# A change to a kernel

A Trainium2 kernel in Tile for eight cores. Each change is traced through the code before it is run; then its result is given, and at the end why.

## The inputs

From the reference program:

~~~python
kernel_name = 'mk_conv_seq_d2_conv_nchw512_r2_19dfc5'
~~~

The reference program's inputs, by name, type and shape, before any split over the cores:

~~~text
x: bfloat16 [16, 256, 32, 32]
L0_conv_gn_w: bfloat16 [256]
L0_conv_gn_b: bfloat16 [256]
L0_conv_qkv_w: bfloat16 [768, 256]
L0_conv_qkv_b: bfloat16 [768]
L0_conv_proj_w: bfloat16 [256, 256]
L0_conv_proj_b: bfloat16 [256]
L1_conv_router_w: bfloat16 [8, 256]
L1_conv_router_b: bfloat16 [8]
L1_conv_w1: bfloat16 [8, 64, 256, 1, 1]
L1_conv_w2: bfloat16 [8, 64, 64, 3, 3]
L1_conv_w3: bfloat16 [8, 256, 64, 1, 1]
L1_conv_g1: bfloat16 [64]
L1_conv_b1: bfloat16 [64]
L1_conv_m1: bfloat16 [64]
L1_conv_v1: bfloat16 [64]
L1_conv_g2: bfloat16 [64]
L1_conv_b2: bfloat16 [64]
L1_conv_m2: bfloat16 [64]
L1_conv_v2: bfloat16 [64]
L1_conv_g3: bfloat16 [256]
L1_conv_b3: bfloat16 [256]
L1_conv_m3: bfloat16 [256]
L1_conv_v3: bfloat16 [256]
~~~

## The kernel

This version passes the check below.

~~~python
import numpy as np
from concourse import mybir, bass
from concourse.libnrt import (PhysicalAddress, get_dma_mask_from_physical,
                              logical_to_physical_core_id)
DT = mybir.dt.bfloat16
F32 = mybir.dt.float32
ALU = mybir.AluOpType
ACT = mybir.ActivationFunctionType
ET = mybir.EngineType
def input_shard_spec():
    return {"x": (("core_a", "core_b", "hbm"), None, None, None)}
def phys_of(logical, node):
    return PhysicalAddress.from_phys(
        logical_to_physical_core_id(logical, node, trn_type="TRN2"), node_id=node)
class Kern:
    def __init__(self, tc, ins, outs):
        self.tc, self.nc, self.ins, self.out = tc, tc.nc, ins, outs[0]
    def evac(self, eng, out, in_, bias=None, relu=False, accum=None):
        nc = self.nc
        if eng == "a":
            func = ACT.Relu if relu else (ACT.Identity if bias is not None else ACT.Copy)
            kw = {}
            if bias is not None:
                kw["bias"] = bias
            if accum is not None:
                kw["accum_out"] = accum
            nc.scalar.activation(out, in_, func, **kw)
        else:
            if bias is None:
                nc.vector.tensor_copy(out, in_)
            elif relu:
                nc.vector.tensor_scalar(out, in_, bias, 0.0, ALU.add, ALU.max)
            elif accum is not None:
                nc.vector.tensor_scalar(out, in_, bias, None, ALU.add, ALU.add, accum_out=accum)
            else:
                nc.vector.tensor_scalar(out, in_, bias, None, ALU.add)
    def setup(self):
        nc, ins, cp = self.nc, self.ins, self.const
        x = ins["x"]
        self.x = [cp.tile([128, 2, 1024], DT, name=f"x{i}") for i in range(2)]
        for t in range(2):
            nc.sync.dma_start(out=self.x[0][:, t], in_=x[0, t * 128:(t + 1) * 128].rearrange("p h w -> p (h w)"))
        eye = nc.inline_tensor(np.eye(128, dtype=np.float32), name="c_eye")
        d64 = (np.arange(128)[:, None] % 64 == np.arange(128)[None, :] % 64).astype(np.float32)
        bd = (np.arange(128)[:, None] // 8 == np.arange(128)[None, :] // 8).astype(np.float32) / 8.0
        d64t = nc.inline_tensor(d64, name="c_d64")
        bdt = nc.inline_tensor(bd, name="c_bd")
        self.ident = cp.tile([128, 128], DT, name="ident")
        self.d64 = cp.tile([128, 128], DT, name="d64")
        self.bd = cp.tile([128, 128], F32, name="bd")
        nc.gpsimd.dma_start(self.ident[:], eye[:])
        nc.gpsimd.dma_start(self.d64[:], d64t[:])
        va = cp.tile([16, 128], DT, name="va")
        vb = cp.tile([64, 128], DT, name="vb")
        qw = cp.tile([128, 6, 256], DT, name="qw")
        nc.scalar.dma_start(out=qw[:], in_=ins["L0_conv_qkv_w"].rearrange("(k p) c -> p k c", p=128))
        nc.scalar.dma_start(out=va[0:2], in_=ins["L0_conv_gn_w"].rearrange("(k c) -> k c", c=128))
        nc.scalar.dma_start(out=va[2:4], in_=ins["L0_conv_gn_b"].rearrange("(k c) -> k c", c=128))
        nc.scalar.dma_start(out=va[4:10], in_=ins["L0_conv_qkv_b"].rearrange("(k c) -> k c", c=128))
        nc.scalar.dma_start(out=va[10:12], in_=ins["L0_conv_proj_b"].rearrange("(k c) -> k c", c=128))
        nc.sync.dma_start(out=self.bd[:], in_=bdt[:])
        nc.sync.dma_start(out=self.x[1][:], in_=x[1].rearrange("(t p) h w -> p t (h w)", p=128))
        pw = cp.tile([128, 2, 256], DT, name="pw")
        nc.sync.dma_start(out=pw[:], in_=ins["L0_conv_proj_w"].rearrange("(k p) c -> p k c", p=128))
        r = 0
        for n in ("g3", "b3", "m3", "v3"):
            nc.sync.dma_start(out=vb[r:r + 2], in_=ins["L1_conv_" + n].rearrange("(k c) -> k c", c=128))
            r += 2
        for n in ("g1", "b1", "m1", "v1", "g2", "b2", "m2", "v2"):
            for h in range(2):
                nc.sync.dma_start(out=vb[r:r + 1, h * 64:(h + 1) * 64], in_=ins["L1_conv_" + n].rearrange("(k c) -> k c", k=1))
            r += 1
        for t in range(2):
            nc.sync.dma_start(out=vb[r:r + 8], in_=ins["L1_conv_router_w"][:, t * 128:(t + 1) * 128])
            r += 8
        nvb = r
        self.rb = cp.tile([1, 8], DT, name="rb")
        nc.sync.dma_start(out=self.rb[:], in_=ins["L1_conv_router_b"].rearrange("(k c) -> k c", k=1))
        w1r = cp.tile([128, 4, 256], DT, name="w1r")
        w2r = cp.tile([128, 4, 576], DT, name="w2r")
        w3r = cp.tile([128, 8, 2, 64], DT, name="w3r")
        nc.sync.dma_start(out=w1r[:], in_=ins["L1_conv_w1"].rearrange("(k e) o i a b -> (e o) k (i a b)", e=2))
        nc.sync.dma_start(out=w2r[:], in_=ins["L1_conv_w2"].rearrange("(k e) o i a b -> (e o) k (i a b)", e=2))
        for t in range(2):
            nc.sync.dma_start(out=w3r[:, :, t], in_=ins["L1_conv_w3"][:, t * 128:(t + 1) * 128].rearrange("e p i a b -> p e (i a b)"))
        self.onesf = cp.tile([128, 128], F32, name="onesf")
        nc.gpsimd.memset(self.onesf[:], 1.0)
        self.onesb = cp.tile([1, 128], DT, name="onesb")
        nc.gpsimd.memset(self.onesb[:], 1.0)
        self.mhalf = cp.tile([128, 8], F32, name="mhalf")
        nc.gpsimd.memset(self.mhalf[:], -0.5)
        wT_ps = [self.psS.tile([128, 1024], DT, name="S", tag="S") for _ in range(2)]
        self.wT = [cp.tile([128, 768], DT, name=f"wT{t}") for t in range(2)]
        for t in range(2):
            for k in (0, 2, 1, 3, 4, 5):
                nc.tensor.transpose(wT_ps[t][:, k * 128:(k + 1) * 128], qw[:, k, t * 128:(t + 1) * 128], self.ident[:])
            self.evac("a", self.wT[t][:], wT_ps[t][:, 0:768])
        va_ps = self.psM.tile([128, 16], DT, name="M", tag="M")
        nc.tensor.transpose(va_ps[:, 0:12], va[0:12], self.ident[0:12, 0:12])
        self.vA = cp.tile([128, 12], F32, name="vA")
        self.evac("v", self.vA[:], va_ps[:, 0:12])
        self.late = (pw, vb, nvb, w1r, w2r, w3r)
    def setup_late(self):
        nc, cp = self.nc, self.const
        pw, vb, nvb, w1r, w2r, w3r = self.late
        pps = self.psM.tile([128, 2, 256], DT, name="M", tag="M")
        self.pT = cp.tile([128, 2, 256], DT, name="pT")
        for t in range(2):
            for k in range(2):
                nc.tensor.transpose(pps[:, t, k * 128:(k + 1) * 128], pw[:, k, t * 128:(t + 1) * 128], self.ident[:])
        self.evac("v", self.pT[:], pps[:])
        yield
        vps = self.psM.tile([128, 64], DT, name="M", tag="M")
        nc.tensor.transpose(vps[:, 0:nvb], vb[0:nvb], self.ident[0:nvb, 0:nvb])
        vB = cp.tile([128, 64], F32, name="vB")
        self.evac("v", vB[:, 0:nvb], vps[:, 0:nvb])
        yield
        self.rwT = cp.tile([128, 16], F32, name="rwT")
        nc.gpsimd.tensor_scalar(self.rwT[:], vB[:, 16:32], 1.0 / 1024.0, 0.0, ALU.mult, ALU.add)
        gv = cp.tile([128, 4, 4], F32, name="gv")
        for i in range(4):
            nc.gpsimd.tensor_copy(gv[:, i, 0:2], vB[:, 2 * i:2 * i + 2])
            nc.gpsimd.tensor_copy(gv[:, i, 2:3], vB[:, 8 + i:9 + i])
            nc.gpsimd.tensor_copy(gv[:, i, 3:4], vB[:, 12 + i:13 + i])
        sc = cp.tile([128, 4], F32, name="bnsc")
        self.bnt = cp.tile([128, 4], F32, name="bnt")
        nc.gpsimd.tensor_scalar(sc[:], gv[:, 3], 1.0, 1e-5, ALU.mult, ALU.add)
        nc.gpsimd.tensor_tensor(sc[:], sc[:], self.mhalf[:, 0:4], ALU.pow)
        nc.gpsimd.tensor_mul(sc[:], sc[:], gv[:, 0])
        nc.gpsimd.tensor_mul(self.bnt[:], sc[:], gv[:, 2])
        nc.gpsimd.tensor_sub(self.bnt[:], gv[:, 1], self.bnt[:])
        yield
        self.w1 = cp.tile([128, 4, 256], DT, name="w1")
        self.w2 = cp.tile([128, 4, 9, 64], DT, name="w2")
        nc.vector.tensor_scalar(self.w1[:], w1r[:], sc[:, 2:3], None, ALU.mult)
        yield
        for k in range(4):
            nc.vector.tensor_scalar(self.w2[:, k], w2r[:, k].rearrange("p (i t) -> p t i", t=9), sc[:, 3:4], None, ALU.mult)
            yield
        w3s = cp.tile([128, 2, 8, 64], DT, name="w3s")
        for t in range(2):
            nc.vector.tensor_scalar(w3s[:, t], w3r[:, :, t], sc[:, t:t + 1], None, ALU.mult)
        yield
        self.w3T = cp.tile([128, 4, 256], DT, name="w3T")
        for k in range(4):
            ps = self.psM.tile([128, 2, 128], DT, name="M", tag="M")
            for t in range(2):
                nc.tensor.transpose(ps[:, t], w3s[:, t, 2 * k:2 * k + 2], self.ident[:])
            self.evac("v", self.w3T[:, k].rearrange("p (t o) -> p t o", t=2), ps[:])
            yield
        self.h1 = [cp.tile([128, 34 * 34 + 8], DT, name=f"h1_{i}") for i in range(2)]
        for i in range(2):
            nc.gpsimd.memset(self.h1[i][:], 0.0)
        yield
    def gn(self, img):
        nc, wp = self.nc, self.work
        x = self.x[img]
        st = wp.tile([128, 2, 2, 6], F32, name="gnst")
        mv = wp.tile([128, 2, 2], F32, name="gnmv")
        for t in range(2):
            for c in range(2):
                nc.vector.bn_stats(st[:, t, c], x[:, t, c * 512:(c + 1) * 512])
            yield
        for t in range(2):
            nc.vector.bn_aggr(mv[:, t], st[:, t])
        m2 = wp.tile([128, 2], F32, name="gnm2")
        nc.vector.tensor_mul(m2[:], mv[:, :, 0], mv[:, :, 0])
        nc.vector.tensor_add(mv[:, :, 1], mv[:, :, 1], m2[:])
        gps = self.psM.tile([128, 2, 2], F32, name="M", tag="M")
        nc.tensor.matmul(gps[:], self.bd[:], mv[:], start=True, stop=True)
        yield
        g = wp.tile([128, 2, 2], F32, name="gng")
        nc.vector.tensor_copy(g[:], gps[:])
        var = wp.tile([128, 2], F32, name="gnvar")
        nc.vector.tensor_mul(var[:], g[:, :, 0], g[:, :, 0])
        nc.vector.tensor_sub(var[:], g[:, :, 1], var[:])
        nc.vector.tensor_scalar(var[:], var[:], 0.0, 1e-5, ALU.max, ALU.add)
        nc.gpsimd.tensor_tensor(var[:], var[:], self.mhalf[:, 0:2], ALU.pow)
        scl = wp.tile([128, 2], F32, name="gnscl")
        sh = wp.tile([128, 2], F32, name="gnsh")
        nc.vector.tensor_mul(scl[:], var[:], self.vA[:, 0:2])
        nc.vector.tensor_mul(sh[:], g[:, :, 0], scl[:])
        nc.vector.tensor_sub(sh[:], self.vA[:, 2:4], sh[:])
        self.xn[img] = xn = wp.tile([128, 2, 1024], DT, name="xn", bufs=2)
        for t in range(2):
            nc.vector.tensor_scalar(xn[:, t], x[:, t], scl[:, t:t + 1], sh[:, t:t + 1], ALU.mult, ALU.add)
            yield
    def qkv(self, img, first):
        nc, wp = self.nc, self.work
        xn = self.xn[img]
        self.q[img] = q = wp.tile([128, 2, 1024], DT, name="q", bufs=2)
        self.k[img] = k = wp.tile([128, 2, 1024], DT, name="k", bufs=2)
        self.v[img] = v = wp.tile([128, 8, 4, 65], DT, name="v", bufs=2)
        nc.gpsimd.memset(v[:, :, :, 64:65], 1.0)
        n = 0
        def proj(dst, oc, mh):
            nonlocal n
            ps = self.psM.tile([128, 512], F32, name="M", tag="M")
            for t in range(2):
                nc.tensor.matmul(ps[:], self.wT[t][:, oc * 128:(oc + 1) * 128], xn[:, t, mh * 512:(mh + 1) * 512],
                                 start=(t == 0), stop=(t == 1))
            self.evac("a" if first and n % 2 else "v", dst[:, oc % 2, mh * 512:(mh + 1) * 512], ps[:],
                      bias=self.vA[:, 4 + oc:5 + oc])
            n += 1
        def vproj(j):
            ps = self.psM.tile([128, 2, 256], F32, name="M", tag="M")
            for i in range(2):
                for t in range(2):
                    nc.tensor.matmul(ps[:, i], xn[:, t, (j + i) * 128:(j + i + 1) * 128], self.wT[t][:, 512:768],
                                     start=(t == 0), stop=(t == 1))
            self.evac("v", v[:, j:j + 2, :, 0:64], ps[:].rearrange("p j (h d) -> p j h d", h=4))
        proj(q, 0, 0)
        proj(k, 2, 0)
        yield
        proj(k, 2, 1)
        yield
        for j in (0, 2, 4, 6):
            vproj(j)
            yield
        proj(q, 1, 0)
        proj(k, 3, 0)
        yield
        proj(k, 3, 1)
        yield
        proj(q, 0, 1)
        yield
        proj(q, 1, 1)
        yield
    def attn_S(self, img, hp, mh, j):
        nc = self.nc
        S = self.psS.tile([128, 2, 512], F32, name="S", tag="S")
        q, k = self.q[img], self.k[img]
        for h in range(2):
            r = slice(h * 64, h * 64 + 64)
            nc.tensor.matmul(S[:, h], k[r, hp, j * 128:(j + 1) * 128], q[r, hp, mh * 512:(mh + 1) * 512],
                             start=True, stop=True)
        P = self.pP.tile([128, 2, 512], DT, name="P")
        nc.scalar.activation(P[:], S[:], ACT.Exp, scale=0.125)
        return P
    def attn_AV(self, img, hp, mh, j, P):
        nc = self.nc
        if j == 0:
            self.av = self.psA.tile([128, 2, 512], F32, name="A", tag="A")
        v = self.v[img]
        for h in range(2):
            for mt in range(4):
                nc.tensor.matmul(self.av[:, h, mt * 65:mt * 65 + 65], P[:, h, mt * 128:(mt + 1) * 128],
                                 v[:, j, hp * 2 + h], start=(j == 0 and mt == 0), stop=(j == 7 and mt == 3))
    def attn_fin(self, img, hp, mh):
        nc, wp = self.nc, self.work
        av = self.av[:, :, 0:260].rearrange("p h (m d) -> p h m d", d=65)
        den = wp.tile([128, 2, 4, 1], F32, name="den", bufs=2)
        nc.vector.reciprocal(den[:], av[:, :, :, 64:65])
        on = wp.tile([128, 4, 2, 64], DT, name="on", bufs=2)
        for h in range(2):
            nc.vector.tensor_tensor(on[:, :, h], av[:, h, :, 0:64], den[:, h].to_broadcast([128, 4, 64]), ALU.mult)
        tp = self.psM.tile([128, 512], DT, name="M", tag="M")
        for mt in range(4):
            nc.tensor.transpose(tp[:, mt * 128:(mt + 1) * 128], on[:, mt], self.ident[:])
        self.evac("v", self.oT[img][:, hp, mh * 512:(mh + 1) * 512], tp[:], bias=self.vA[:, 8 + hp:9 + hp])
    def proj(self, img, mh, tail):
        nc, wp = self.nc, self.work
        oT, x, x1 = self.oT[img], self.x[img], self.x1[img]
        for oc in range(2):
            ps = self.psM.tile([128, 512], F32, name="M", tag="M")
            cols = slice(mh * 512, mh * 512 + 512)
            for t in range(2):
                nc.tensor.matmul(ps[:], self.pT[:, t, oc * 128:(oc + 1) * 128], oT[:, t, cols], start=(t == 0), stop=False)
            nc.tensor.matmul(ps[:], self.ident[:], x[:, oc, cols], start=False, stop=True)
            self.evac("a" if tail and oc else "v", x1[:, oc, cols], ps[:], bias=self.vA[:, 10 + oc:11 + oc],
                      accum=self.pool_[img][:, oc, mh:mh + 1])
            yield
    def conv(self, img, tail):
        nc, wp = self.nc, self.work
        x1, h1 = self.x1[img], self.h1[img]
        pr = wp.tile([128, 4, 8], F32, name="pr")
        for oc in range(2):
            nc.vector.tensor_tensor(pr[:, 2 * oc:2 * oc + 2], self.rwT[:, oc * 8:oc * 8 + 8].unsqueeze(1).to_broadcast([128, 2, 8]),
                                    self.pool_[img][:, oc].unsqueeze(2).to_broadcast([128, 2, 8]), ALU.mult)
        lg = self.psM.tile([128, 8], F32, name="M", tag="M")
        nc.tensor.matmul(lg[:], self.onesb[:], self.rb[:], start=True, stop=False)
        for i in range(4):
            nc.tensor.matmul(lg[:], self.onesf[:], pr[:, i], start=False, stop=(i == 3))
        th = wp.tile([128, 8], F32, name="th")
        nc.scalar.activation(th[:], lg[:], ACT.Tanh, scale=0.5)
        rs = wp.tile([128, 4], F32, name="rs")
        thv = th[:].rearrange("p (k e) -> p e k", e=2)
        for h in range(2):
            r = slice(h * 64, h * 64 + 64)
            nc.vector.tensor_scalar(rs[r], thv[r, h], 0.5, 0.5, ALU.mult, ALU.add)
        R = wp.tile([128, 4, 128], DT, name="R")
        nc.vector.tensor_tensor(R[:], self.d64[:].unsqueeze(1).to_broadcast([128, 4, 128]),
                                rs[:].unsqueeze(2).to_broadcast([128, 4, 128]), ALU.mult)
        yield
        W1 = wp.tile([128, 2, 128], DT, name="W1")
        ps = self.psM.tile([128, 2, 128], F32, name="M", tag="M")
        for t in range(2):
            for k in range(4):
                nc.tensor.matmul(ps[:, t], self.w1[:, k, t * 128:(t + 1) * 128], R[:, k], start=(k == 0), stop=(k == 3))
        self.evac("v", W1[:], ps[:])
        yield
        W2 = wp.tile([128, 6, 64], DT, name="W2")
        w2v = self.w2
        ps = self.psM.tile([128, 6, 64], F32, name="M", tag="M")
        for kh in range(3):
            for k in range(4):
                nc.tensor.matmul(ps[:, kh], w2v[:, k, 3 * kh:3 * kh + 2], R[:, k, 0:64], start=(k == 0), stop=(k == 3))
            yield
        for kh in range(3):
            for k in range(4):
                nc.tensor.matmul(ps[0:64, 3 + kh], w2v[:, k, 3 * kh + 2], R[:, k, 0:64], start=(k == 0), stop=(k == 3))
            yield
        self.evac("v", W2[:, 0:3], ps[:, 0:3])
        self.evac("v", W2[0:64, 3:6], ps[0:64, 3:6])
        W3 = wp.tile([128, 256], DT, name="W3")
        ps = self.psM.tile([128, 256], F32, name="M", tag="M")
        for k in range(4):
            nc.tensor.matmul(ps[:], R[:, k], self.w3T[:, k], start=(k == 0), stop=(k == 3))
        self.evac("v", W3[:], ps[:])
        yield
        h1v = h1[:, 0:34 * 34].rearrange("p (r c) -> p r c", c=34)
        h1s = h1[:, 0:34 * 34 + 1]
        for mh in range(2):
            ps = self.psM.tile([128, 512], F32, name="M", tag="M")
            for t in range(2):
                nc.tensor.matmul(ps[:], W1[:, t], x1[:, t, mh * 512:(mh + 1) * 512], start=(t == 0), stop=(t == 1))
            psv = ps[:].rearrange("p (r c) -> p r c", c=32)
            r0 = 1 + mh * 16
            self.evac("v", h1v[0:64, r0:r0 + 16, 1:33], psv[0:64], bias=self.bnt[0:64, 2:3], relu=True)
            self.evac("a" if tail else "v", h1v[64:128, r0:r0 + 16, 0:32], psv[64:128], bias=self.bnt[64:128, 2:3], relu=True)
            yield
        ps = self.psM.tile([128, 512], F32, name="M", tag="M")
        for i in range(6):
            kh = i % 3
            for c in range(2):
                r0 = kh + 16 * c
                if i < 3:
                    lhsT, rhs = W2[:, kh], h1v[:, r0:r0 + 16, 0:32]
                else:
                    lhsT, rhs = W2[0:64, 3 + kh], h1v[0:64, r0:r0 + 16, 2:34]
                nc.tensor.matmul(ps[c * 64:c * 64 + 64], lhsT, rhs, start=(i == 0), stop=(i == 5))
            yield
        h2 = wp.tile([128, 512], DT, name="h2")
        self.evac("v", h2[:], ps[:], bias=self.bnt[:, 3:4], relu=True)
        yield
        y = self.y[img]
        for oc in range(2):
            pss = [self.psM.tile([128, 512], F32, name="M", tag="M") for _ in range(2)]
            for c in range(2):
                nc.tensor.matmul(pss[c][:], self.ident[:], x1[:, oc, c * 512:(c + 1) * 512], start=True, stop=False)
            for c in range(2):
                r = slice(c * 64, c * 64 + 64)
                nc.tensor.matmul(pss[c][:], W3[r, oc * 128:(oc + 1) * 128], h2[r], start=False, stop=True)
            for c in range(2):
                self.evac("a" if tail and c else "v", y[:, oc, c * 512:(c + 1) * 512], pss[c][:],
                          bias=self.bnt[:, oc:oc + 1], relu=True)
            yield
    def send(self, cc, img):
        nc, tc, out = self.nc, self.tc, self.out
        y, ev = self.y[img], self.every[img]
        for arm in tc.SwitchCoreId([ET.Pool, ET.SP]):
            me = arm.logical % 8
            base = arm.logical - me
            pa0 = phys_of(base, arm.node_id_4)
            if me:
                mask = get_dma_mask_from_physical(arm.pa.phys, pa0.phys)
                for oc in range(2):
                    cc.remote_dma(ev[oc][:, me - 1], y[:, oc], remote_sem=cc.sems[img * 2 + oc], pid=pa0.pnc,
                                  routing_id=pa0.rid, dma_engine_mask=mask)
            else:
                n = sum(bin(get_dma_mask_from_physical(phys_of(base + s, arm.node_id_4).phys, pa0.phys)).count("1")
                        for s in range(1, 8))
                for oc in range(2):
                    ch = slice(oc * 128, oc * 128 + 128)
                    nc.sync.dma_start(out=out[img, ch].rearrange("p h w -> p (h w)"), in_=y[:, oc])
                    cc.wait_inc(cc.sems[img * 2 + oc], n, acquire=[ev[oc][:]])
                    nc.sync.dma_start(out=out[2 + img::2, ch].rearrange("s p h w -> p s (h w)"), in_=ev[oc][:])
    def run(self):
        tc, nc = self.tc, self.nc
        self.xn, self.q, self.k, self.v = {}, {}, {}, {}
        with (tc.sbuf_pool(name="const", bufs=1) as self.const,
              tc.sbuf_pool(name="work", bufs=1) as self.work,
              tc.sbuf_pool(name="pp", bufs=6) as self.pP,
              tc.psum_pool(name="psS", bufs=2) as self.psS,
              tc.psum_pool(name="psA", bufs=1) as self.psA,
              tc.psum_pool(name="psM", bufs=2) as self.psM):
            cp = self.const
            self.oT = [cp.tile([128, 2, 1024], DT, name=f"oT{i}") for i in range(2)]
            self.x1 = [cp.tile([128, 2, 1024], DT, name=f"x1_{i}") for i in range(2)]
            self.y = [cp.tile([128, 2, 1024], DT, name=f"y{i}") for i in range(2)]
            self.pool_ = [cp.tile([128, 2, 2], F32, name=f"pool{i}") for i in range(2)]
            self.every = [[cp.tile([128, 7, 1024], DT, name=f"ev{i}{o}") for o in range(2)] for i in range(2)]
            evs = [e[:] for pair in self.every for e in pair]
            self.setup()
            for _ in self.gn(0):
                pass
            qk = self.qkv(0, True)
            for _ in range(2):
                next(qk)
            def chain(*gens):
                for g in gens:
                    yield from g
            with tc.collective(replica_groups=[list(range(8))], shared_outs=evs, sems=5) as cc:
                passed = cc.remote_sem_update_broadcast(cc.sems[4]).ins
                fill = chain(qk, self.setup_late(), self.gn(1), self._lazy(lambda: self.qkv(1, False)))
                steps = [(i, hp, mh, j) for i in range(2) for mh in range(2) for hp in range(2) for j in range(8)]
                pend = []
                post = []
                def do_av():
                    (i, hp, mh, j), P = pend.pop(0)
                    self.attn_AV(i, hp, mh, j, P)
                    if j == 7:
                        self.attn_fin(i, hp, mh)
                        if hp == 1:
                            post.append(self.proj(i, mh, i == 1 and mh == 1))
                            if mh == 1:
                                post.append(self.conv(i, i == 1))
                                post.append(self._lazy(lambda: self._send(cc, i)))
                for n, s in enumerate(steps):
                    pend.append((s, self.attn_S(*s)))
                    if n == 0:
                        for _ in range(4):
                            next(qk)
                    if len(pend) > 2:
                        do_av()
                    if n < 32:
                        self._adv(fill, 1)
                        if n == 31:
                            self._adv(fill, 1000)
                    if post:
                        if not self._adv(post[0], 1):
                            post.pop(0)
                while pend:
                    do_av()
                while post:
                    self._adv(post.pop(0), 1000)
                cc.wait_inc(cc.sems[4], passed.remote_sem_inc(), acquire=evs)
    def _lazy(self, f):
        yield from f()
    def _send(self, cc, i):
        self.send(cc, i)
        yield
    @staticmethod
    def _adv(g, n):
        for _ in range(n):
            try:
                next(g)
            except StopIteration:
                return False
        return True
def kernel(tc, ins, outs):
    Kern(tc, ins, outs).run()
~~~

## The check

Each version is built for the chip and then run in the instruction-level simulator with its race detector on. The run must end, and the outputs must be finite and agree with the reference within bounds. A version can fail by a data race, a semaphore race, a deadlock, NaN or inf, wrong values, a read of memory that it has not written, or a refusal by the build. The simulator fills memory that was never written with NaN and refuses most reads of bytes that still belong to an earlier tile. Tile gives a tile its slot at its first write; tiles of one tag take their slots in the order in which the code first writes them, while other ready work may be reordered; a deadlock over slots is found when the kernel is built. The race detector takes semaphore waits and drains, with what follows from them, as order. Queue order serves between TensorE's matmuls and transposes, except in the row-tile case below; on another engine it does not order a compute instruction's write after an earlier compute instruction's read, whatever the distance. It also counts as data races, when nothing orders them, two engines on one PSUM bank and 32-partition quadrant, reads included; two matmuls from different row tiles of one tiling mode into one bank and quadrant; and two Pool instructions in which different Q7 cores both read or both write the same 16 partitions, the cores being counted from each operand's start partition. A wait on an engine's compute instruction covers its earlier compute instructions. Most reads of SBUF or PSUM bytes last written under another tensor's name are refused, padding included.

## Change 1, to the kernel above

~~~diff
--- before.py
+++ after.py
@@ -246,18 +246,76 @@
             for mt in range(4):
                 nc.tensor.matmul(self.av[:, h, mt * 65:mt * 65 + 65], P[:, h, mt * 128:(mt + 1) * 128],
                                  v[:, j, hp * 2 + h], start=(j == 0 and mt == 0), stop=(j == 7 and mt == 3))
-    def attn_fin(self, img, hp, mh):
+    def attn_norm(self, img, hp, mh, mts=4, av=None, rec=None):
         nc, wp = self.nc, self.work
+        if rec is None:
+            rec = self.rec[img][:, mh * 2 + hp]
         av = self.av[:, :, 0:260].rearrange("p h (m d) -> p h m d", d=65)
-        den = wp.tile([128, 2, 4, 1], F32, name="den", bufs=2)
-        nc.vector.reciprocal(den[:], av[:, :, :, 64:65])
+        nc.vector.reciprocal(rec, av[:, :, :, 64:65])
         on = wp.tile([128, 4, 2, 64], DT, name="on", bufs=2)
         for h in range(2):
-            nc.vector.tensor_tensor(on[:, :, h], av[:, h, :, 0:64], den[:, h].to_broadcast([128, 4, 64]), ALU.mult)
+            nc.vector.tensor_tensor(on[:, :, h], av[:, h, :, 0:64], rec[:, h].to_broadcast([128, 4, 64]), ALU.mult)
+        return on
+    def attn_tr(self, img, hp, mh, on):
+        nc = self.nc
         tp = self.psM.tile([128, 512], DT, name="M", tag="M")
         for mt in range(4):
             nc.tensor.transpose(tp[:, mt * 128:(mt + 1) * 128], on[:, mt], self.ident[:])
         self.evac("v", self.oT[img][:, hp, mh * 512:(mh + 1) * 512], tp[:], bias=self.vA[:, 8 + hp:9 + hp])
+    def attn_fin(self, img, hp, mh):
+        self.attn_tr(img, hp, mh, self.attn_norm(img, hp, mh))
+    def flag(self, img):
+        nc, wp = self.nc, self.work
+        rec = self.rec[img][:].rearrange("p u h m o -> p (u h m o)")
+        low = wp.tile([128, 32], F32, name="glow")
+        cnt = wp.tile([128, 1], F32, name="gcnt")
+        good = wp.tile([128, 32], F32, name="ggood")
+        nc.vector.tensor_scalar(low[:], rec, 1e25, None, ALU.is_le)
+        nc.vector.scalar_tensor_tensor(good[:], rec, 1e-25, low[:], ALU.is_ge, ALU.mult, accum_out=cnt[:])
+        ps = self.psM.tile([1, 1], F32, name="M", tag="M")
+        nc.tensor.matmul(ps[:], cnt[:], self.onesf[:, 0:1], start=True, stop=True)
+        n = wp.tile([1, 1], mybir.dt.int32, name="gn_ok", bufs=2)
+        nc.vector.tensor_copy(n[:], ps[:])
+        return n
+    def guard(self, img):
+        nc, tc, wp = self.nc, self.tc, self.work
+        q, k, v = self.q[img], self.k[img], self.v[img]
+        n = self.flags[img]
+        rv = nc.values_load(n[0:1, 0:1], min_val=0, max_val=4096)
+        with tc.If(rv < 4096):
+            for mh in range(2):
+                for hp in range(2):
+                    self.av = self.psA.tile([128, 2, 512], F32, name="A", tag="A")
+                    for h in range(2):
+                        r = slice(h * 64, h * 64 + 64)
+                        for mt in range(4):
+                            m = slice(mh * 512 + mt * 128, mh * 512 + mt * 128 + 128)
+                            S = self.psS.tile([128, 2, 512], F32, name="S", tag="S")
+                            for c in range(2):
+                                nc.tensor.matmul(S[:, c], q[r, hp, m], k[r, hp, c * 512:(c + 1) * 512],
+                                                 start=True, stop=True)
+                            mx = wp.tile([128, 1], F32, name="gmx")
+                            nc.vector.tensor_reduce(mx[:], S[:].rearrange("p a b -> p (a b)"),
+                                                    mybir.AxisListType.X, ALU.max)
+                            nc.vector.tensor_scalar(mx[:], mx[:], -0.125, None, ALU.mult)
+                            P = self.pP.tile([128, 2, 512], DT, name="P")
+                            nc.scalar.activation(P[:], S[:], ACT.Exp, scale=0.125, bias=mx[:])
+                            tp = self.psM.tile([128, 2, 4, 128], DT, name="M", tag="M")
+                            for j in range(8):
+                                nc.tensor.transpose(tp[:, j // 4, j % 4], P[:, j // 4, (j % 4) * 128:(j % 4 + 1) * 128],
+                                                    self.ident[:])
+                            PT = self.pP.tile([128, 2, 512], DT, name="P")
+                            nc.vector.tensor_copy(PT[:], tp[:].rearrange("p a b c -> p a (b c)"))
+                            for j in range(8):
+                                nc.tensor.matmul(self.av[:, h, mt * 65:mt * 65 + 65],
+                                                 PT[:, j // 4, (j % 4) * 128:(j % 4 + 1) * 128], v[:, j, hp * 2 + h],
+                                                 start=(j == 0), stop=(j == 7))
+                    rec = wp.tile([128, 2, 4, 1], F32, name="grec")
+                    self.attn_tr(img, hp, mh, self.attn_norm(img, hp, mh, rec=rec[:]))
+                for _ in self.proj(img, mh, False):
+                    pass
+            for _ in self.conv(img, False):
+                pass
     def proj(self, img, mh, tail):
         nc, wp = self.nc, self.work
         oT, x, x1 = self.oT[img], self.x[img], self.x1[img]
@@ -357,6 +415,7 @@
             yield
     def send(self, cc, img):
         nc, tc, out = self.nc, self.tc, self.out
+        self.guard(img)
         y, ev = self.y[img], self.every[img]
         for arm in tc.SwitchCoreId([ET.Pool, ET.SP]):
             me = arm.logical % 8
@@ -390,6 +449,8 @@
             self.y = [cp.tile([128, 2, 1024], DT, name=f"y{i}") for i in range(2)]
             self.pool_ = [cp.tile([128, 2, 2], F32, name=f"pool{i}") for i in range(2)]
             self.every = [[cp.tile([128, 7, 1024], DT, name=f"ev{i}{o}") for o in range(2)] for i in range(2)]
+            self.rec = [cp.tile([128, 4, 2, 4, 1], F32, name=f"rec{i}") for i in range(2)]
+            self.flags = {}
             evs = [e[:] for pair in self.every for e in pair]
             self.setup()
             for _ in self.gn(0):
@@ -412,6 +473,8 @@
                     if j == 7:
                         self.attn_fin(i, hp, mh)
                         if hp == 1:
+                            if mh == 1:
+                                self.flags[i] = self.flag(i)
                             post.append(self.proj(i, mh, i == 1 and mh == 1))
                             if mh == 1:
                                 post.append(self.conv(i, i == 1))
~~~

### Trace

1. The hunks in order.
- `attn_fin` splits into `attn_norm` and `attn_tr`. The reciprocal goes to `self.rec[img][:, mh * 2 + hp]` instead of the work tile `den`; `on` and tag M are used as before.
- `flag` is new. It adds work tiles `glow`, `gcnt`, `ggood`, `gn_ok` (bufs=2), one M tile [1,1], one fp32 matmul and one int32 copy.
- `guard` is new. It holds `values_load` and `tc.If(rv < 4096)`, with a full recomputation inside on tags A, S, P and M and on `gmx`, `grec`, `on`, `oT`, `x1`, `pool_`, `h1` and `y`.
- `send` calls `guard(img)` first.
- `run` adds two `rec` tiles of 128 bytes per partition and the `flags` dict, and calls `flag(i)` when hp == 1 and mh == 1.

2. Shapes of the split. `self.rec[i]` is [128,4,2,4,1], so index `mh * 2 + hp` leaves [128,2,4,1], the shape of the old `den`. The source `av[:, :, :, 64:65]` has the same shape. `rec[:, h]` is [128,4,1] and broadcasts to [128,4,64]. Then `on` is returned and `attn_tr` transposes it. The argument `av=None` is overwritten by the next assignment and does nothing.

3. Does `flag` read unwritten bytes of `rec`? For image 0, units 0, 1, 2, 3 are (mh,hp) = (0,0), (0,1), (1,0), (1,1). `do_av` calls `self.attn_fin(i, hp, mh)` before `self.flags[i] = self.flag(i)`, and the flag is taken only at (1,1). All 32 floats per partition are written under the name `rec` by then. `onesf` is filled by a Pool memset in `setup`.

4. Operands of `flag`. `low` is 1.0 where rec <= 1e25. `scalar_tensor_tensor` takes two SBUF inputs, both starting at partition 0, so the Vector quadrant hazard does not arise. The accumulator gives a [128,1] fp32 count. The matmul has K=128, M=1, N=1 in fp32, as `bd` already has, and writes one word in one bank. VectorE reads it into an int32 tile; PSUM reads allow any dtype, per the Trainium skill's PSUM page. The printed lines do not show how the accumulator combines. If it adds, each partition gives 32, and 128 × 32 = 4096.

5. Values. Each denominator is a sum of 1024 exponentials of scaled scores. For ordinary scores a reciprocal is near 1e-3, far inside [1e-25, 1e25]. So n = 4096, `rv < 4096` is false, and the body is skipped. 4096 is exact in fp32 and equals `max_val`. If the accumulator combined in another way, the body would run, so the body must be correct too.

6. Where does `guard(0)` fall among image 1's attention steps? The danger is that `self.av = self.psA.tile(...)` inside it rebinds the tile into which `attn_AV` is accumulating, with psA holding one slot. Count: step s is popped at n = s + 2. Step 31 is popped at n=33, which appends proj, conv and send to `post`. The projection yields at n=33 and 34 and ends at n=35. `conv` yields 1 (R) + 1 (W1) + 6 (W2) + 1 (W3) + 2 + 6 + 1 + 2 = 20 times, at n=36 to 55, and ends at n=56. Send runs at n=57.

7. At n=57 `do_av` has just popped step 55. Image 1 units are 32–39, 40–47, 48–55 and 56–63, so step 55 has j=7 and its `attn_fin` is done. The next pop, at n=58, is step 56 with j=0, where `if j == 0:` creates a fresh `self.av`. The rebinding therefore falls exactly between two groups. The earlier `post` entry from step 15 (n=17 to 19) is gone by n=33, so it shifts nothing. The entry from step 47 queues behind send.

8. Slots at n=57. `pend` holds the P tiles of steps 56 and 57, which are two of six. The body allocates P and PT per pass, and each is freed inside the body by the transposes or the AV matmuls. Four free slots cover it with no wait on a later instruction. Both S tiles of steps 56 and 57 are last read by their Exp, which is earlier in code. No M tile is half open: `fill` was drained at n=31, and proj(1,0) has not started. The A tile of step 55 is last read by `attn_norm`. No slot cycle is found.

9. `guard(1)` runs after `pend` is empty, from the last `post` loop, behind proj and conv of image 1. Nothing later uses `self.av`. The two `gn_ok` slots hold one flag per image. `lambda: self._send(cc, i)` binds the `i` of its own `do_av` call, so it does not drift.

10. The body, in case it is taken. `q[img]`, `k[img]`, `v[img]` have two slots each and two images, so image 0 is still intact. S is [query, key]: lhsT `q[r, hp, m]` against 512 key columns per bank, one bank each. Max times -0.125 as bias gives exp(0.125·s − 0.125·max). `tp` is 2 × 4 × 128 bf16 = 2048 bytes, one bank. Key block j maps to `[j // 4, j % 4]` on both sides. In `av`, each mt's `start=(j == 0)` clears bits of the bank, but earlier mt groups there are complete and data stays, by the skill's PSUM rules. `proj` and `conv` rewrite `x1`, `pool_`, `h1` and `y` from whole inputs. h1's borders stay zero, because `conv` writes the same positions again.

11. Ordering around the branch. The lower rows of h1, y and pool are tile objects, so writes inside and reads outside are tracked by Tile. Correction to the wording: h1's border cells, not rows, are what must stay zero, and they do. `remote_dma` reads `y` after the guard in code. Core 0's wait for the other seven cores depends only on their sends, and those do not wait for core 0's If, so no cross-core cycle appears.

12. Space. Growth is 256 bytes for `rec` plus a few tiles of at most 128 bytes, while `den` goes. The printed tiles are well below the usable limit: `every` takes 57,344 bytes and the rest is mostly 4 KiB tiles. PSUM stays at 4 + 2 + 2 = 8 banks, since no new tile exceeds its tag's size.

13. Weighing. No fault is established. The riskiest new access is the rebinding of `self.av` inside `guard(0)` during image 1, closed by `if j == 0:` at step 56, popped at n=58. What remains open is the builder's handling of a data-dependent If inside the collective and the accumulator form of `scalar_tensor_tensor`, which the printed lines do not show. The forecast is a pass.

Verdict before the run: it passes the check (chance of passing: 75 in 100).

### Result

The version deadlocked.

~~~text
concourse.bass_interp.DeadlockException: Deadlock detected!
Tile P_1419 (needed by I-1411, BassTileConditionalBlock from kernel.py::285) is waiting for a slot of tag 'P' (without tag= or offset=, a tile's tag is its name) of pool 'pp' (bufs=6); only 2 of that tag's slots are held (by P_1364, P_1377), but this control-flow block can't start until as many are free as its body uses.
If the tiles on a line above must be live at the same time, raise bufs= for their tag or give some of them another tag.
Core 0, ins I-2447, BassTileSwitchBlock from kernel.py::420 deadlocked waiting for instruction I-2445, InstTensorScalarPtr from kernel.py::32 to complete in instruction I-2447
Core 0, ins I-2447, BassTileSwitchBlock from kernel.py::420 deadlocked waiting for instruction I-2438, InstTensorScalarPtr from kernel.py::32 to complete in instruction I-2447
Core 0, ins I-3729, InstMatmult from kernel.py::235 deadlocked waiting for instruction I-2297, InstMatmult from kernel.py::295 to start in instruction I-3729
Core 0, ins I-3730, InstMatmult from kernel.py::235 deadlocked waiting for instruction I-3729, InstMatmult from kernel.py::235 to start in instruction I-3730
Core 0, ins I-3730, InstMatmult from kernel.py::235 deadlocked waiting for instruction I-2297, InstMatmult from kernel.py::295 to start in instruction I-3730
Core 0, ins I-3732, InstActivation from kernel.py::238 deadlocked waiting for instruction I-3730, InstMatmult from kernel.py::235 to complete in instruction I-3732
Core 0, ins I-3732, InstActivation from kernel.py::238 deadlocked waiting for instruction I-3729, InstMatmult from kernel.py::235 to complete in instruction I-3732
Core 0, ins I-3732, InstActivation from kernels/tile_own_234c7ecd85
~~~

## Trying a fix

The message says that the conditional block I-1411 cannot start because tag P of pool pp (bufs=6) has two slots held, by P_1364 and P_1377, and the block wants as many free as its body uses. Those two are likely the P tiles of steps 56 and 57: send for image 0 runs at n=57, with both in `pend`. The body writes 64 tiles of tag P, so it likely claims all six slots, more than the four free. Step 56's `attn_AV` is later in code and needs the only A slot after the body, so neither side moves. The two `self.pP.tile` lines in `guard` set this off. The body needs slots that no pending step holds. Separate tags supply them; emptying `pend` first would disturb the pipeline. The message is cut after I-3732.

~~~diff
--- before.py
+++ after.py
@@ -299,5 +299,5 @@
                                                     mybir.AxisListType.X, ALU.max)
                             nc.vector.tensor_scalar(mx[:], mx[:], -0.125, None, ALU.mult)
-                            P = self.pP.tile([128, 2, 512], DT, name="P")
+                            P = wp.tile([128, 2, 512], DT, name="gP")
                             nc.scalar.activation(P[:], S[:], ACT.Exp, scale=0.125, bias=mx[:])
                             tp = self.psM.tile([128, 2, 4, 128], DT, name="M", tag="M")
@@ -305,5 +305,5 @@
                                 nc.tensor.transpose(tp[:, j // 4, j % 4], P[:, j // 4, (j % 4) * 128:(j % 4 + 1) * 128],
                                                     self.ident[:])
-                            PT = self.pP.tile([128, 2, 512], DT, name="P")
+                            PT = wp.tile([128, 2, 512], DT, name="gPT")
                             nc.vector.tensor_copy(PT[:], tp[:].rearrange("p a b c -> p a (b c)"))
                             for j in range(8):
~~~

Tags gP and gPT occur only in `guard`, so the block no longer asks for slots that steps 56 and 57 hold. One slot each is enough, because each tile is read out before its successor is written. They add 4 KiB per partition, to a total near 177 KiB. Tags A, S and M have no holder at n=57 whose last use is later in code. A second fault in the branch or the register load may still be hidden. Chance of passing: 79 in 100.

The patched version passed the check.

The pass confirms that the wait over tag P was what stopped this build, and that slots apart from `pp` end it. It does not show how many slots the block claims, which both the cause and the trace guess, nor whether the simulator took the branch; the patched version was not run on a chip. The patch cures the fault and keeps the whole guard, giving up 4 KiB per partition. Popping the pending steps before `send` would not mend it by itself: step 56 would open its group in the only A slot, which is in use until step 63, and `guard(0)` would then ask for that slot and rebind `self.av` in the middle of the group.

## Why change 1 failed

The rule that decides the case is printed in the message: a control-flow block cannot start until as many slots are free as its body uses. Before the change no data-dependent block stood between a step's `attn_S` and its `attn_AV`. Each P tile took one slot, and an AV step that needed nothing from a later tile gave it back, so two or three pending steps fitted easily.

A block inverts this. Its demand falls due at entry, while the order of first writes in the one-slot A tag puts the pending steps' release behind it. The wait thus needs both tags: P holds the block back, and A holds back whatever would free P. The printed part of the message names only P; the part of A follows from the code and from Tile's order of first writes. The patch breaks it at P and leaves the order on A as it is, which is harmless once no pending tile keeps the block from starting.

On a chip. The build stops while the instructions are being ordered, so no program exists and nothing reaches a chip.

The trace in hindsight. Step 8 went wrong. It counted two P tiles held, as the message confirms, and then wrote "Four free slots cover it with no wait on a later instruction". That assumed slots are taken and freed pass by pass inside the body, as in straight-line code. What the body uses should have been set against what is free when the block starts.

Step 8 also asked only whether earlier tiles free the A slot for the guard. The other direction was printed: `if j == 0:` at step 56 makes an A tile after the guard's, in a pool with `bufs=1`. Step 13 used that same line to close the Python rebinding, which was right, but it says nothing about slots. Step 6's count of n=57 holds, and so does step 8's finding for the S, M and A tiles made earlier: the patched version still uses those tags in the body and builds.

To carry over. When a change puts a `tc.If` that allocates from shared tags into a software pipeline, count the slots its body uses against those free at its entry. Then check whether the holders of the rest can be released without the block having run.
